# Top-four latent attention, then a ternary-weight gated feed-forward, with norms

A Trainium2 kernel in raw Bass, and a series of changes to it. Each change is traced through the code, then its result is given.

The kernel works through chunks of 512 tokens, four tiles of 128 rows, in bodies named "first", "second", "mid", "last" and "tail"; body `i` does attention for chunk `i` and the feed-forward of chunk `i - 1`. The PE multiplies into the PSUM tensors `ug` and `ring`. The ACT does exponentials, tanh, signs and the high fp16 halves, the Pool most low halves and the normalising, the DVE top-four selection, statistics and weight rounding, and the SP queue loads and transposes. During the first two bodies the feed-forward weights are rounded by the DVE (`rounded`) and turned into ternary fp16 by the ACT (`tern_ready`), piece by piece in `TERN_ORDER`. The engines are ordered against one another by explicit semaphores, most of whose awaited counts grow by a fixed amount per body.

## The inputs

The reference program's inputs, by name, type and shape:

~~~text
L0_attn_hidden_states: float32 [2, 2048, 512]
L0_attn_Wq: float32 [512, 512]
L0_attn_bq: float32 [512]
L0_attn_Wk: float32 [512, 512]
L0_attn_bk: float32 [512]
L0_attn_Wv: float32 [512, 512]
L0_attn_bv: float32 [512]
L0_attn_Wo: float32 [512, 512]
L0_attn_bo: float32 [512]
L0_attn_latent_keys: float32 [64, 512]
L0_ffn_W_up: float32 [2048, 512]
L0_ffn_W_gate: float32 [2048, 512]
L0_ffn_W_down: float32 [512, 2048]
~~~

## The kernel

This version passes the check below. Parts that the changes do not touch are left out, as marked.

~~~python
from contextlib import ExitStack
import concourse.bass as bass
from concourse import mybir
ALU = mybir.AluOpType
ACT = mybir.ActivationFunctionType
AX = mybir.AxisListType
F32 = mybir.dt.float32
F16 = mybir.dt.float16
U32 = mybir.dt.uint32
P = 128
D = 512
KD = D // P
H = 16
HD = D // H
NL = 64
TOPK = 4
E = 2048
NE = E // P
TT = 4
CH = TT * P
PADS = 8 - TOPK
LW = NL + PADS
EPS = 1e-5
QEPS = 1e-8
PAD = -3.0e38
HIT = -1.0e30
XS = 2.0 ** 11
WS = 2.0 ** 13
AS = 2.0 ** 5
PROJ = AS / (XS * WS)
PS = 2.0 ** 11
HS = 2.0 ** -26
TINY = 2.0 ** -99
NPIECE = 8
MAGIC = 1.5 * 2.0 ** 23
HT = CH // 2
LATL = KD * 2 * NL
LATV = H // 2 * HD
SMALL = LATL + LATV + 2 * KD
# ... lines 40 to 59 left out
def build(nc, x, Wq, Wv, Wo, small, bo, Wu, Wg, Wd, out):
    NCH = x.shape[0] * x.shape[1] // CH
    with ExitStack() as ctx:
        def sb(name, shape, dt=F32):
            return ctx.enter_context(nc.sbuf_tensor(name, shape, dt))
        def sem(name):
            return ctx.enter_context(nc.semaphore(name))
        TU = sb("TU", [P, KD * E], F16)
        TG = sb("TG", [P, KD * E], F16)
        TD = sb("TD", [P, NE * D], F16)
# ... lines 70 to 80 left out
        XT = sb("XT", [P, 2, KD, CH], F16)
# ... lines 82 to 84 left out
        PT = sb("PT", [P, 2, 8, CH], F16)
# ... lines 86 to 138 left out
        ug = ctx.enter_context(nc.psum_tensor("ug", [P, 4, CH], F32))
        ring = ctx.enter_context(nc.psum_tensor("ring", [P, 4, CH], F32))
        PER = {}
        def csem(name, n):
            PER[name] = n
            return sem(name)
# ... lines 145 to 153 left out
        kept, nby_saved = sem("kept"), sem("nby_saved")
        l_done, l_ready = sem("l_done"), sem("l_ready")
        top8, v8_ready, d4_ready, e4_ready = sem("top8"), sem("v8_ready"), sem("d4_ready"), sem("e4_ready")
        sum_ready, recip_ready = sem("sum_ready"), sem("recip_ready")
        replaced, shifted, e_ready = sem("replaced"), sem("shifted"), sem("e_ready")
        p_raw, p_ready = sem("p_raw"), sem("p_ready")
        p_hi, p_lo, p_t = sem("p_hi"), sem("p_lo"), sem("p_t")
        vw_done, a32_ready, a_hi, a_lo = sem("vw_done"), sem("a32_ready"), sem("a_hi"), sem("a_lo")
        wo_done, y_ready = sem("wo_done"), sem("y_ready")
        y_stats, y_mean, y_var, y_rstd = (sem(f"y_{n}") for n in ("stats", "mean", "var", "rstd"))
        x1_ready = sem("x1_ready")
        ln2_stats, ln2_mean, ln2_var, ln2_rstd, ln2_bias = (sem(f"ln2_{n}") for n in ("stats", "mean", "var", "rstd", "bias"))
        xn2_ready = sem("xn2_ready")
# ... lines 167 to 189 left out
        FREED = {"S": (tern_step, 2), "Q": (q32_ready, KD), "L": (l_ready, 8),
                 "VW": (a32_ready, KD), "WO": (y_ready, TT)}
        def wait(eng, s, c, per, n):
            v = c * per + max(n, 0)
            if not isinstance(v, int) or v > 0:
                eng.wait_ge(s, v)
        hT32 = hT[:, :, :, :].rearrange("p s e t -> p (s e t)").bitcast(F32)
        pt32 = PT[:, :, :, :].rearrange("p s j t -> p (s j t)").bitcast(F32)
        x1t32 = X1T[:, :, :, :].rearrange("p s k t -> p (s k t)").bitcast(F32)
        ugt32 = ugt[:, :, :].rearrange("p a b -> p (a b)")
        tu32, tg32, td32 = (T[:, :].bitcast(F32) for T in (TU, TG, TD))
        raw_q = x1[:, :, :].rearrange("p t d -> p (t d)")
        raw_v, raw_o = tg32[:, 0:2048], tg32[:, 2048:4096]
# ... lines 203 to 207 left out
        def piece(flat, q):
            return flat[:, 1024 * q:1024 * q + 1024]
# ... lines 210 to 217 left out
        ASUM_DVE = (0, 1)
        ASUM_ACT = (16, 17, 18, 19) + tuple(range(2, 16)) + tuple(range(20, 24))
        TERN_ORDER = (0, 8, 1, 9, 4, 12, 2, 10, 5, 13, 3, 11, 6, 14, 7, 15, 22, 23, 16, 17, 20, 21, 18, 19)
        def after_tern(*pieces):
            return max(TERN_ORDER.index(n) for n in pieces) + 1
        def matrix(n):
            w, q = n // NPIECE, n % NPIECE
            if w < 2:
                return (tu, tg)[w][:, :, 256 * q:256 * q + 256]
            return td[:, 2 * q:2 * q + 2, :]
        def source(n):
            w, q = n // NPIECE, n % NPIECE
            return stages[w][q].rearrange("p (k e) -> p k e", k=KD) if w < 2 else again_d[q].rearrange("p (j d) -> p j d", j=2)
# ... lines 231 to 233 left out
        def residual(is_last):
            return x_in if is_last else x1
        def split_buffers(kind, c, t):
            if kind == "first" and c == 0:
                return (qaT[t // 2][:, :, :].rearrange("p k t -> p (k t)").bitcast(F32)[:, (t % 2) * D:(t % 2 + 1) * D],
                        PT[:, 0, 2 * t:2 * t + 2, :].rearrange("p k t -> p (k t)"))
            if kind == "first":
                return Lb[:, t % 2, 0:D // NL, 0:NL], out_buf[t % 2].bitcast(F16)
            return xn[:, :], halves[:, t % 2, :]
        def prob_halves(kind, t):
            if kind == "first" and t == 1:
                return row[:, :, :].rearrange("p a d -> p (a d)").bitcast(F16).rearrange("p (s d) -> p s d", s=2)
            return halves[:, :, :]
        def wide(v, rows):
            return v.rearrange("p (a l) -> p a l", l=NL) if len(rows.shape) == 3 else v
        def half_cols(h):
            return slice(HT * h, HT * h + HT)
        def a32(kind, m, h):
            if kind == "first":
                return x1_kept[:, HT * (m % 2):HT * (m % 2) + HT]
            return p32[:, m % 2, :]
        def chunk(v, c):
            return v[c] if isinstance(c, int) else v[bass.ds(c, 1)].rearrange("a p t d -> (a p) t d")
        def down_bank(kind, t):
            if kind == "last" and t >= 2:
                return ring[:, plans["last"][("WO", 0, t - 2)][0], :]
            return ug[:, t, :]
        def guard_sums(g):
            return ring[:, 3, 2 * g:2 * g + 2]
        def weight_sum(w):
            return (ring[:, 3, 0:1], ring[:, 0, 0:1], ring[:, plans["second"][("S", 0, 0)][0], 0:1])[w]
        plans = {kind: ring_plan(kind) for kind in ("first", "second", "mid", "last", "tail")}
        def bodies(eng, body):
            body(0, "first", True, False, True)
            body(1, "second", True, True, True)
# ... lines 269 to 272 left out
        WSCALE = (0, 2, 3)
        POOL_LO = ("first", "second")
        block = ctx.enter_context(nc.Block())
        @block.sync
        def _(sp):
            def load_ffn(w, W, *pieces):
                for q in pieces:
                    sp.dma_start(stages[w][q], W[q]).then_inc(w_loaded[NPIECE * w + q], 16)
            def transpose_rows(dst, t, src, done):
                sp.dma_start_transpose(dst[:, :, :, t * P:(t + 1) * P].rearrange("p s k t -> p (s k) t"),
                                       src).then_inc(done, 16)
# ... lines 284 to 302 left out
            load_ffn(1, Wg, *range(NPIECE))
            sp.dma_start(bo_b[:, :], bo.rearrange("(a d) -> a d", a=1).broadcast_to([P, D])).then_inc(bo_loaded, 16)
            def body(i, kind, att, ffn, nxt):
                def s1(t):
# ... lines 307 to 311 left out
                def t2(c, t):
                    wait(sp, x1_lo, i + c, TT, t + 1)
                    sp.sem_inc(own_wait_sp, 1)
                    wait(sp, ug_done, i + c, NE, 0)
                    sp.sem_inc(own_wait_sp, 1)
                    if kind == "first" and t == 0:
                        sp.wait_ge(tern_ready, after_tern(0, 8))
                    transpose_rows(X1T, t, halves[:, t % 2, :], x1_t[t % 2])
                def pt(t):
                    wait(sp, p_lo, i, TT, t + 1)
                    sp.sem_inc(own_wait_sp, 1)
                    wait(sp, vw_done, i, KD, 0)
                    sp.sem_inc(own_wait_sp, 1)
                    sp.dma_start_transpose(PT[:, :, :, t * P:(t + 1) * P].rearrange("p s k t -> p (s k) t"),
                                           prob_halves(kind, t).rearrange("p s d -> p (s d)")).then_inc(p_t, 16)
                def out(t):
                    wait(sp, out_ready, i - 1, TT, t + 1)
                    sp.dma_start(chunk(ov, i - 1)[:, t, :], out_buf[t % 2]).then_inc(out_stored[t], 16)
                def reload(t):
                    if t == TT - 1:
                        wait(sp, kept, i - 1, 1, 1)
# ... lines 333 to 336 left out
                def down_piece(q, again=False):
                    sp.dma_start((again_d if again else stage_d)[q], Wd[q]).then_inc(w_loaded[2 * NPIECE + q], 16)
# ... lines 339 to 341 left out
                if kind == "first":
                    sp.wait_ge(wt_lo[0], KD)
                    for t in range(TT):
                        sp.dma_start(x1[:, t, :], xv[0, :, t, :]).then_inc(x_res_loaded[t], 16)
                    sp.wait_ge(asum_done, ASUM_ACT.index(19) + 1)
                    for t in range(TT):
                        pt(t)
# ... lines 349 to 399 left out
        def _(pe):
            def body(i, kind, att, ffn, nxt):
# ... lines 402 to 410 left out
                def total(dst, src, ready, n, done):
                    pe.wait_ge(ready, n)
                    pe.matmul(dst, ones[:, :], src, start=True, stop=True).then_inc(done, 1)
# ... lines 414 to 431 left out
                def q_half(m, h):
# ... lines 433 to 437 left out
                    project(0, ring[:, m, :], m, True, half_cols(h)).then_inc((qa_done, q_done)[h], 1)
                def logits(*tiles):
                    if kind != "first":
                        banks = {(t, b): ring[:, bank_of("L", 0, 2 * t + b), :] for t in tiles for b in range(2)}
# ... lines 442 to 451 left out
                    for g in range(KD):
                        if kind == "first":
                            wait(pe, qa_lo if 0 in tiles else q_lo, i, KD, g + 1)
                        elif 0 in tiles:
                            wait(pe, q_lo, i, KD, g + 1)
# ... lines 457 to 465 left out
                def v(m):
                    if kind == "first":
                        wait(pe, l_ready, i, 8, m + 1)
                        if m == 0:
                            pe.wait_ge(wt_lo[1], KD)
                        bank = ug[:, m, :]
                    else:
                        bank = ring[:, bank_of("VW", 0, m), :]
                    last = project(1, bank, m, False)
                    if m == KD - 1:
                        last.then_inc(v_read, 1)
                def weigh_half(h):
                    pe.wait_ge(*((latV_split[1], 1), (va32_ready, KD))[h])
                    wait(pe, p_t, i, 16 * TT, 32 * h + 32)
                    pe.sem_inc(own_wait_pe, 1)
                    for a in range(2):
                        for n, (b, c) in enumerate(((0, 0), (0, 1), (1, 0))):
                            for r in range(4):
                                for s in range(2):
                                    rows = slice(64 * s, 64 * s + 64)
                                    last = pe.matmul(ug[32 * r:32 * r + 32, 2 * a + s, half_cols(h)], latV[b][rows, 4 * a + r, :],
                                                     PT[rows, c, 4 * a + r, half_cols(h)], start=False, stop=(n == 2), skip_group_check=True)
                                    if n == 2 and r == 3:
                                        last.then_inc((va_done, vw_done)[h], 1)
                def weigh(a):
                    banks = [plan[("VW", 0, 2 * a + s)][0] for s in range(2)]
                    if a == 0:
                        wait(pe, p_t, i, 16 * TT, 16 * TT)
                        pe.sem_inc(own_wait_pe, 1)
                    for n, (b, c) in enumerate(((0, 0), (0, 1), (1, 0))):
                        for r in range(4):
                            for s in range(2):
                                rows = slice(64 * s, 64 * s + 64)
                                last = pe.matmul(ring[32 * r:32 * r + 32, banks[s], :], latV[b][rows, 4 * a + r, :],
                                                 PT[rows, c, 4 * a + r, :], start=False, stop=(n == 2), skip_group_check=True)
                                if n == 2 and r == 3:
                                    last.then_inc(vw_done, 1)
                def wo(t):
# ... lines 504 to 518 left out
                    last.then_inc(wo_done, 1)
                def upgate(e, half=None):
                    if kind == "second" and e == 0 and not half:
                        wait(pe, a32_ready, j, KD, KD)
# ... lines 523 to 530 left out
                    if not half:
                        wait(pe, h32_ready, j, NE, e - 1)
                    for s, w in ((0, tu), (1, tg)):
                        for k in range(KD):
# ... lines 535 to 539 left out
                def down(t, of=range(NE)):
                    wait(pe, h32_ready, j, NE, NE - 1 if t < 2 else NE)
                    if kind == "last" and t >= 2:
                        wait(pe, y_ready, i, TT, t - 1)
                    late = kind == "second" and t == 0
                    first, final = of[0] == 0, of[-1] == (7 if late else NE - 1)
                    for e in of:
                        if late and e % 2 == 0:
                            pe.wait_ge(tern_ready, after_tern(2 * NPIECE + e // 2))
                        if t == 0:
                            wait(pe, h_lo, j, NE, e + 1)
                        for a in range(2):
                            last = pe.matmul(down_bank(kind, t), hT[:, a, e, t * P:(t + 1) * P], td[:, e, :],
                                             start=(first and e == of[0] and a == 0), stop=(final and e == of[-1] and a == 1))
                    if final:
                        last.then_inc(dn_done, 1)
                if kind == "first":
                    pe.wait_ge(consts, 2)
                    total(guard_sums(0), mg[:, 0:2], mg_ready, 1, ma_ready)
                    for m in range(KD):
                        q_half(m, 0)
# ... lines 561 to 595 left out
                        total(ring[:, bank_of("S", 0, 0), 0:1], tot[:, 2:3], tot_ready, 3, tota_ready)
                    if att and e in logits_after:
                        logits(2 + logits_after.index(e))
                if att:
                    v(0)
                    v(1)
                    down(0, (*range(4), *range(8, NE), *range(4, 8)) if kind == "second" else range(NE))
                    down(1, range(NE if nxt else NE // 2))
                    v(2)
                    v(3)
                    weigh(0)
                    weigh(1)
                    if nxt:
# ... lines 609 to 621 left out
        def _(act):
            def body(i, kind, att, ffn, nxt):
                plan = plans[kind]
                j = i - 1
                def s1_rows(c, t):
# ... lines 627 to 640 left out
                    wait(act, xn1_ready, i + c, TT, t + 1)
                    if kind == "first" and c == 0:
                        pass
                    elif kind == "first" and t < 2:
                        wait(act, p_raw, i, TT, TT)
                    elif t < 2:
                        wait(act, p_t, i + c, 16 * TT, 0)
                    else:
                        wait(act, x_t[t % 2], i + c - 1, 32, 16)
                    act.activation(wide(half[:, 0:D], rows), rows, ACT.Copy).then_inc(x_hi, 1)
                def t2_rows(c, t):
                    wait(act, ln2_bias, i + c, TT, t + 1)
                    if t:
                        wait(act, x1_lo, i + c, TT, t)
                    elif kind == "first":
                        act.wait_ge(asum_done, ASUM_ACT.index(2 * NPIECE - 1) + 1)
                    elif nxt:
                        wait(act, x_lo, i + 1, TT, TT)
                    else:
                        wait(act, x1_lo, i - 1, TT, TT)
                    act.activation(xn[:, :], residual(kind == "last" and c == 0)[:, t, :], ACT.Identity, scale=rsx[:, t % 2:t % 2 + 1],
                                   bias=nbx[:, t % 2:t % 2 + 1]).then_inc(xn2_ready, 1)
                    wait(act, xn2_ready, i + c, TT, t + 1)
                    if t >= 2:
                        wait(act, x1_t[t % 2], i + c, 32, 16)
                    elif kind == "first":
                        wait(act, p_t, i, 16 * TT, 16 * TT)
                    elif nxt:
                        wait(act, x_t[t % 2], i, 32, 32)
                    else:
                        wait(act, p_t, i, 16 * TT, 16 * TT)
                    act.activation(halves[:, t % 2, 0:D], xn[:, :], ACT.Copy).then_inc(x1_hi, 1)
                def weights_hi(w):
                    act.wait_ge(scales, 1 if w == 0 else 2)
                    for k in range(KD):
                        act.activation(wT[w][0][:, k, :], (raw_q, raw_v, raw_o)[w][:, k * D:(k + 1) * D], ACT.Copy,
                                       scale=up[:, WSCALE[w]:WSCALE[w] + 1]).then_inc(wt_hi[w], 1)
                def latL_hi():
                    act.activation(latL[0][:, :, :].rearrange("p g c -> p (g c)"), latL_in, ACT.Copy, scale=up[:, 1:2]).then_inc(latL_split[0], 1)
                def latV_hi():
                    act.activation(latV[0][:, :, :].rearrange("p j d -> p (j d)"), latV_in, ACT.Copy, scale=up[:, 2:3]).then_inc(latV_split[0], 1)
                def abs_sum(n):
# ... lines 683 to 688 left out
                    act.activation(late_junk if n >= 20 else junk, stages[n // NPIECE][n % NPIECE], ACT.Abs,
                                   accum_out=asum[:, n:n + 1]).then_inc(asum_done, 1)
                def sign(n):
                    act.wait_ge(rounded, after_tern(n))
                    act.activation(matrix(n), source(n), ACT.Sign, bias=nmagic[:, 0:1]).then_inc(tern_ready, 1)
# ... lines 694 to 715 left out
                def q(m):
# ... lines 717 to 725 left out
                    act.activation(qaT[0][:, m, :], p32[:, m % 2, :], ACT.Copy).then_inc(q_hi, 1)
                def logits(*tiles):
                    for t in tiles:
                        for b in range(2):
# ... lines 730 to 739 left out
                def exp4(t):
                    wait(act, d4_ready, i, TT, t + 1)
                    act.activation(d4[:, t % 2, :, :], d4[:, t % 2, :, :], ACT.Exp).then_inc(e4_ready, 1)
                def exps(t):
                    wait(act, shifted, i, TT, t + 1)
                    act.activation(Lb[:, t % 2, :, 0:NL], Lb[:, t % 2, :, 0:NL], ACT.Exp).then_inc(e_ready, 1)
                def probs_hi(t):
                    wait(act, p_ready, i, TT, t + 1)
                    if kind == "first" and t == 1:
                        act.wait_ge(latV_split[1], 1)
                        wait(act, scales, 0, 1, 2)
                    elif t:
                        wait(act, p_t, i, 16 * TT, 16 * t)
                    for s in range(2):
                        if t == 0 and ffn:
                            wait(act, x1_t[s], i - 1, 32, 32)
                    act.activation(prob_halves(kind, t)[:, 0, :], Pb, ACT.Copy, scale=1.0 if kind in POOL_LO else PS).then_inc(p_hi, 1)
                def vw(m):
                    wait(act, vw_done, i, KD, m + 1)
# ... lines 759 to 767 left out
                def keep_residual():
                    wait(act, x1_ready, i, TT, 0)
                    wait(act, f_sum, j, TT, 0)
                    act.activation(x1_kept[:, :], x1[:, TT - 1, :], ACT.Copy).then_inc(kept, 1)
                def tanh(e):
                    wait(act, ug_done, j, NE, e + 1)
                    wait(act, h32_ready, j, NE, e - 1)
                    act.activation(ugt[:, e % 2, :], ug[:, 2 * (e % 2), :], ACT.Tanh, scale=cu[:, 0:1]).then_inc(tanh_ready, 1)
                def shift_residual(t):
                    act.wait_ge(xn2_ready, TT * NCH)
                    act.wait_ge(x1_lo, TT * NCH)
                    act.activation(x_in[:, t, :], x_in[:, t, :], ACT.Identity, bias=nby_last[:, t:t + 1]).then_inc(res_shifted, 1)
                def hidden_hi(e):
                    wait(act, h32_ready, j, NE, e + 1)
                    if e == 0:
                        wait(act, dn_done, j, TT, 0)
                    act.activation(hT[:, 0, e, :], ugt[:, 2 + e % 2, :], ACT.Copy).then_inc(h_hi, 1)
# ... lines 785 to 866 left out
                        if m < 2:
                            t2_rows(-1, 2 + m)
                if kind == "second":
                    sign(4)
                    sign(12)
                late = kind == "second"
                SIGN_AT = {0: (2,), 1: (10,), 2: (5, 13), 3: (3, 11), 4: (6,), 5: (14,), 6: (7, 15), 8: (22,), 9: (23,), 10: (16,), 11: (17,), 12: (20,), 13: (21,)}
                SUM_AT = {2: (4,), 3: (5,), 4: (6, 7)}
                exp4_at = (4, 7, 12) if late else (3, 6, 11, 15)
                exps_at = (6, 10, 15) if late else (5, 9, 13)
                probs_at = (9, 13) if late else (7, 11, 15)
                logits_at = (9, 13) if late else (7, 11)
                for e in range(NE):
                    if ffn:
                        tanh(e)
                        if e:
                            hidden_hi(e - 1)
                    if not att:
# ... lines 885 to 900 left out
                        probs_hi(probs_at.index(e))
                    if e in logits_at:
                        logits(2 + logits_at.index(e))
                if ffn:
                    hidden_hi(NE - 1)
                if late:
                    exp4(3)
                    sign(18)
                    probs_hi(2)
                    sign(19)
                if att:
                    exps(3)
                    probs_hi(3)
                if att and ffn:
                    f_rows(0)
                if nxt:
# ... lines 917 to 939 left out
        def _(pool):
            pool.memset(nh[:, :], -0.5).then_inc(consts, 1)
            pool.memset(nmagic[:, :], -MAGIC)
            pool.memset(ones[:, :], 1.0).then_inc(consts, 1)
            pool.memset(Lb[:, :, :, NL:LW], PAD).then_inc(padded, 1)
            pool.wait_ge(consts, 2)
            def rstd(dst, src, width, var_ready, c, per, n, done):
                wait(pool, var_ready, c, per, n)
                pool.tensor_tensor(dst, src, nh[:, 0:width], ALU.pow).then_inc(done, 1)
            def ln1_rstd_of(c):
                rstd(rs1[:, :], va1[:, :], TT, ln1_var, c, 1, 1, ln1_rstd)
            def x0_lo(t):
                pool.wait_ge(x_hi, t + 1)
                rows, half = split_buffers("first", 0, t)
                pool.tensor_tensor(half[:, D:2 * D], rows, half[:, 0:D], ALU.subtract).then_inc(x_lo, 1)
            def body(i, kind, att, ffn, nxt):
                j = i - 1
                def low_q(m):
                    wait(pool, q_hi, i, KD, m + 1)
                    pool.tensor_tensor(qaT[1][:, m, :], p32[:, m % 2, :], qaT[0][:, m, :], ALU.subtract).then_inc(q_lo, 1)
# ... lines 960 to 966 left out
                def low_a_half(m, h):
# ... lines 968 to 970 left out
                    pool.tensor_tensor(qaT[1][:, m, cols], a32(kind, m, h), qaT[0][:, m, cols], ALU.subtract).then_inc(lo, 1)
                def probs_lo(t):
                    wait(pool, p_hi, i, TT, t + 1)
                    half = prob_halves(kind, t)
                    pool.tensor_tensor(half[:, 1, :], Pb, half[:, 0, :], ALU.subtract).then_inc(p_lo, 1)
                def low_a(m):
                    wait(pool, a_hi, i, KD, m + 1)
                    pool.tensor_tensor(qaT[1][:, m, :], p32[:, m % 2, :], qaT[0][:, m, :], ALU.subtract).then_inc(a_lo, 1)
                def shift(t):
                    wait(pool, replaced, i, TT, t + 1)
                    buf = Lb[:, t % 2, :, 0:NL]
                    pool.tensor_tensor(buf, buf, v8[:, t % 2, :, 0:1].broadcast_to([P, H, NL]), ALU.subtract).then_inc(shifted, 1)
                def normalise(t):
                    wait(pool, recip_ready, i, TT, t + 1)
                    wait(pool, p_lo, i, TT, t)
                    factor = r4[:, t % 2, :]
                    if kind in POOL_LO:
                        factor = r4p[:, t % 2, :]
                        pool.tensor_scalar(factor, r4[:, t % 2, :], PS, None, ALU.mult).then_inc(recip_scaled, 1)
                        wait(pool, recip_scaled, i, TT, t + 1)
                    wait(pool, p_raw, i, TT, t + 1)
                    pool.tensor_tensor(Pb.rearrange("p (h l) -> p h l", h=H), Lb[:, t % 2, :, 0:NL],
                                       factor.rearrange("p (h a) -> p h a", a=1).broadcast_to([P, H, NL]),
                                       ALU.mult).then_inc(p_ready, 1)
                def hidden_lo(e):
                    wait(pool, h_hi, j, NE, e + 1)
                    pool.tensor_tensor(hT[:, 1, e, :], ugt[:, 2 + e % 2, :], hT[:, 0, e, :], ALU.subtract).then_inc(h_lo, 1)
                def rstd_y(t):
                    rstd(rsy[:, t % 2:t % 2 + 1], vay[:, t % 2:t % 2 + 1], 1, y_var, i, TT, t + 1, y_rstd)
                def rstd_x(c, t):
                    rstd(rsx[:, t % 2:t % 2 + 1], vax[:, t % 2:t % 2 + 1], 1, ln2_var, i + c, TT, t + 1, ln2_rstd)
                def f_out(t):
                    wait(pool, f_sum, j, TT, t + 1)
                    pool.tensor_tensor(out_buf[t % 2], out_buf[t % 2], residual(kind == "tail")[:, t, :],
                                       ALU.add).then_inc(out_ready, 1)
                def f_shift(t):
                    wait(pool, f_sum, j, TT, t + 1)
                    pool.tensor_tensor(out_buf[t % 2], out_buf[t % 2], nbf[:, t % 2:t % 2 + 1].broadcast_to([P, D]),
                                       ALU.add).then_inc(out_ready, 1)
                def s1_lo(c, t):
                    wait(pool, x_hi, i + c, TT, t + 1)
                    rows, half = split_buffers(kind, c, t)
                    pool.tensor_tensor(wide(half[:, D:2 * D], rows), rows, wide(half[:, 0:D], rows), ALU.subtract).then_inc(x_lo, 1)
                def rstd_f(t):
                    rstd(rsf[:, t % 2:t % 2 + 1], vaf[:, t % 2:t % 2 + 1], 1, f_var, j, TT, t + 1, f_rstd)
# ... lines 1016 to 1059 left out
                normalise_at = (7, 11) if late else (4, 8, 12)
                for e in range(NE):
                    if ffn:
                        hidden_lo(e)
                    if not att:
                        continue
                    if late and e in (9, 13):
                        probs_lo((9, 13).index(e))
                    if e in shift_at:
                        shift(shift_at.index(e))
                    if e in normalise_at:
                        normalise(normalise_at.index(e))
                if late:
                    normalise(2)
                    shift(3)
                    probs_lo(2)
                    normalise(3)
                if nxt:
                    ln1_rstd_of(i + 1)
                if att and not late:
                    normalise(3)
                if late:
                    probs_lo(3)
                if kind == "tail":
                    for t in range(TT):
                        rstd_f(t)
                    return
                if ffn:
                    rstd_f(0)
# ... lines 1089 to 1127 left out
        def _(dve):
            def maxima(src, loaded, col):
                dve.wait_ge(loaded, 16)
                dve.tensor_reduce(mx[:, col:col + 1], src, AX.X, ALU.max, apply_absolute_value=True).then_inc(mx_ready, 1)
            def powers(g):
                cols, one = slice(2 * g, 2 * g + 2), slice(g, g + 1)
                at = 6 * g
                dve.wait_ge(ma_ready, g + 1)
                dve.tensor_scalar(sc[:, cols], guard_sums(g), TINY, None, ALU.max).then_inc(sc_step, 1)
                dve.wait_ge(sc_step, at + 1)
                dve.tensor_scalar(sc[:, cols].bitcast(U32), sc[:, cols].bitcast(U32), 0x7F800000, None,
# ... lines 1139 to 1143 left out
                dve.tensor_scalar(up[:, cols], inv[:, cols], WS, None, ALU.mult)
                dve.tensor_scalar(upb[:, one], inv[:, 2 * g:2 * g + 1], AS, None, ALU.mult).then_inc(sc_step, 1)
                dve.tensor_scalar(clo[:, one], clo[:, one], (float(HD) ** -0.5, 1.0)[g] / (AS * WS), None, ALU.mult).then_inc(sc_step, 1)
                dve.wait_ge(sc_step, at + 6)
                dve.tensor_scalar((bqs, bvs)[g][:, :], (bqc, bvc)[g][:, :], upb[:, one], None, ALU.mult).then_inc(scales, 1)
            def abs_sum(n):
                dve.wait_ge(w_loaded[n], 16)
                dve.tensor_reduce(asum[:, n:n + 1], stages[n // NPIECE][n % NPIECE], AX.X, ALU.add, apply_absolute_value=True).then_inc(own_asum, 1)
            def tern_total(w):
                pieces = range(NPIECE * w, NPIECE * w + NPIECE)
                dve.wait_ge(asum_done, max(ASUM_ACT.index(n) + 1 for n in pieces if n in ASUM_ACT))
                if w == 0:
                    dve.wait_ge(own_asum, len(ASUM_DVE))
                dve.reduce_sum(tot[:, w:w + 1], asum[:, NPIECE * w:NPIECE * w + NPIECE], AX.X).then_inc(tot_ready, 1)
            def tern_scale_of(w):
                dve.wait_ge(tota_ready, w + 1)
                dve.tensor_scalar(sw[:, w:w + 1], weight_sum(w), 1.0 / (E * D), QEPS, ALU.mult, ALU.add).then_inc(tern_step, 1)
# ... lines 1161 to 1164 left out
                dve.wait_ge(tern_scale, w + 1)
            def round_to(n):
                w, src = n // NPIECE, (again_d if n >= 2 * NPIECE else stages[n // NPIECE])[n % NPIECE]
                if w == 2:
                    q = n % NPIECE
                    dve.wait_ge(w_loaded[n], 32 if q < 4 else 16)
                dve.tensor_scalar(src, src, iw[:, w:w + 1], MAGIC, ALU.mult, ALU.add).then_inc(rounded, 1)
            def ffn_scales():
                dve.tensor_tensor(cf[:, 0:1], sw[:, 0:1], sw[:, 1:2], ALU.mult).then_inc(tern_step, 1)
                dve.wait_ge(tern_step, 4)
# ... lines 1175 to 1179 left out
            def body(i, kind, att, ffn, nxt):
# ... lines 1181 to 1197 left out
                def ln1_biases(c):
                    wait(dve, ln1_rstd, i + c, 1, 1)
                    dve.scalar_tensor_tensor(out=nb1[:, :], in0=mv1[:, :, 0], scalar=-1.0, in1=rs1[:, :],
                                             op0=ALU.mult, op1=ALU.mult).then_inc(ln1_bias, 1)
                def s1_lo(c, t):
                    wait(dve, x_hi, i + c, TT, t + 1)
                    rows, half = split_buffers(kind, c, t)
                    dve.tensor_tensor(half[:, D:2 * D], rows, half[:, 0:D], ALU.subtract).then_inc(x_lo, 1)
# ... lines 1206 to 1221 left out
                def keep_bias():
                    dve.tensor_copy(nby_kept[:, :], nby[:, TT - 1:TT]).then_inc(nby_saved, 1)
                def t2_lo(c, t):
                    wait(dve, x1_hi, i + c, TT, t + 1)
                    dve.tensor_tensor(halves[:, t % 2, D:2 * D], xn[:, :], halves[:, t % 2, 0:D], ALU.subtract).then_inc(x1_lo, 1)
                def hidden(e):
                    wait(dve, tanh_ready, j, NE, e + 1)
                    dve.scalar_tensor_tensor(out=ugt[:, e % 2, :], in0=ugt[:, e % 2, :], scalar=1.0,
                                             in1=ug[:, 2 * (e % 2), :], op0=ALU.add, op1=ALU.mult).then_inc(t1_ready, 1)
                    wait(dve, t1_ready, j, NE, e + 1)
                    wait(dve, h_lo, j, NE, e - 1)
                    dve.scalar_tensor_tensor(out=ugt[:, 2 + e % 2, :], in0=ugt[:, e % 2, :], scalar=HS,
                                             in1=ug[:, 2 * (e % 2) + 1, :], op0=ALU.mult, op1=ALU.mult).then_inc(h32_ready, 1)
                def maxes(t, b):
                    wait(dve, l_ready, i, 8, 2 * t + b + 1)
                    if b == 0:
                        wait(dve, shifted, i, TT, t - 1)
                    dve.sem_inc(own_wait, 1)
                    for h in (8 * a + 4 * b + c for a in range(2) for c in range(4)):
                        last = dve.max(v8[:, t % 2, h, :], Lb[:, t % 2, h, 0:NL])
                    if b:
                        last.then_inc(top8, 1)
                def slots(t):
                    wait(dve, top8, i, TT, t + 1)
                    dve.memset(v8[:, t % 2, :, TOPK:8], PAD).then_inc(v8_ready, 1)
                    wait(dve, recip_ready, i, TT, t - 1)
                    dve.tensor_tensor(d4[:, t % 2, :, :], v8[:, t % 2, :, 0:TOPK],
                                      v8[:, t % 2, :, 0:1].broadcast_to([P, H, TOPK]), ALU.subtract).then_inc(d4_ready, 1)
                def replace(t, b):
                    wait(dve, v8_ready, i, TT, t + 1)
                    wait(dve, p_raw, i, TT, t)
                    if ffn and t == 0 and b == 0:
                        for o in (2, 3):
                            wait(dve, out_stored[o], j, 16, 0)
                    dve.sem_inc(own_wait, 1)
                    for h in range(8 * b, 8 * b + 8):
                        last = dve.match_replace(Lr[:, h, :], v8[:, t % 2, h, :], Lb[:, t % 2, h, :], HIT)
                    if b:
                        last.then_inc(replaced, 1)
                def sums(t):
                    wait(dve, e4_ready, i, TT, t + 1)
                    dve.tensor_reduce(s4[:, t % 2, :], d4[:, t % 2, :, :], AX.X, ALU.add).then_inc(sum_ready, 1)
                    wait(dve, sum_ready, i, TT, t + 1)
                    wait(dve, p_ready, i, TT, t - 1)
                    dve.reciprocal(r4[:, t % 2, :], s4[:, t % 2, :]).then_inc(recip_ready, 1)
                def select(t):
                    wait(dve, e_ready, i, TT, t + 1)
                    buf = Lb[:, t % 2, :, 0:NL]
                    dve.scalar_tensor_tensor(out=buf, in0=Lr[:, :, 0:NL], scalar=HIT, in1=buf,
                                             op0=ALU.is_equal, op1=ALU.mult).then_inc(p_raw, 1)
                def probs_lo(t):
                    wait(dve, p_hi, i, TT, t + 1)
                    dve.scalar_tensor_tensor(out=halves[:, 1, :], in0=Pb, scalar=PS, in1=halves[:, 0, :],
                                             op0=ALU.mult, op1=ALU.subtract).then_inc(p_lo, 1)
                def f_a(t):
                    s = t % 2
# ... lines 1278 to 1296 left out
                def f_centre(t):
                    s = t % 2
                    wait(dve, out_ready, j, TT, t - 1)
                    wait(dve, out_stored[(t + 2) % 4], j, 16, 16 if t >= 2 else 0)
                    dve.tensor_scalar(out_buf[s], down_bank(kind, t), mvf[:, s, 0:1], None, ALU.subtract).then_inc(f_bias, 1)
                def f_close(t):
                    s = t % 2
# ... lines 1304 to 1317 left out
                def y_a(t):
                    s = t % 2
                    wait(dve, wo_done, i, TT, t + 1)
                    if kind == "first" and t == 0:
                        dve.wait_ge(bo_loaded, 16)
                    wait(dve, x1_ready, i, TT, t - 1)
                    dve.scalar_tensor_tensor(out=row[:, s, :], in0=ring[:, plan[("WO", 0, t)][0], :], scalar=clo[:, 1:2],
                                             in1=bo_b[:, :], op0=ALU.mult, op1=ALU.add).then_inc(y_ready, 1)
# ... lines 1326 to 1330 left out
                    wait(dve, y_mean, i, TT, t + 1)
                    dve.tensor_scalar(vay[:, s:s + 1], mvy[:, s, 1:2], EPS, None, ALU.add).then_inc(y_var, 1)
                def y_b(t):
                    s = t % 2
# ... lines 1335 to 1339 left out
                    buf = residual(kind == "last")[:, t, :]
                    dve.scalar_tensor_tensor(out=buf, in0=row[:, s, :], scalar=rsy[:, s:s + 1], in1=buf, op0=ALU.mult, op1=ALU.add).then_inc(x1_ready, 1)
                    dve.tensor_scalar((nby_last if kind == "last" else nby)[:, t:t + 1], mvy[:, s, 0:1], rsy[:, s:s + 1], -1.0, ALU.mult, ALU.mult)
                    wait(dve, x1_ready, i, TT, t + 1)
                    dve.bn_stats(stx[:, s, :], buf).then_inc(ln2_stats, 1)
                    wait(dve, ln2_stats, i, TT, t + 1)
# ... lines 1346 to 1436 left out
                    round_to(10)
                    round_to(5)
                    round_to(13)
                    return
                late = kind == "second"
                if late:
                    AFTER = {0: [(round_to, 3)], 1: [(round_to, 11)], 2: [(round_to, 6), (maxes, 0, 0), (maxes, 0, 1)],
                             3: [(round_to, 14), (slots, 0), (replace, 0, 0)], 4: [(round_to, 7), (replace, 0, 1), (sums, 0)],
                             5: [(round_to, 15), (tern_total, 2), (maxes, 1, 0)], 6: [(maxes, 1, 1), (slots, 1), (select, 0)],
                             7: [(tern_scale_of, 2), (round_to, 22), (ffn_scales,), (replace, 1, 0)],
                             8: [(round_to, 23), (replace, 1, 1), (sums, 1)], 9: [(round_to, 16)],
                             10: [(round_to, 17), (select, 1), (maxes, 2, 0)], 11: [(round_to, 20), (maxes, 2, 1), (slots, 2)],
                             12: [(round_to, 21), (replace, 2, 0)], 13: [(replace, 2, 1), (sums, 2)],
                             14: [(maxes, 3, 0)], 15: [(maxes, 3, 1), (slots, 3), (select, 2)]}
                else:
                    AFTER = {0: [], 1: [(maxes, 0, 0), (maxes, 0, 1)],
                         2: [(slots, 0), (replace, 0, 0)], 3: [(replace, 0, 1), (sums, 0)],
                         4: [(maxes, 1, 0), (maxes, 1, 1)], 5: [(slots, 1), (select, 0)],
                         6: [(replace, 1, 0)], 7: [(replace, 1, 1), (sums, 1)],
                         8: [(probs_lo, 0), (maxes, 2, 0)], 9: [(maxes, 2, 1), (select, 1)],
# ... lines 1457 to 1462 left out
                    if nxt and e == 0:
                        keep_bias()
                    if att:
                        for f, *a in AFTER[e]:
                            f(*a)
                if late:
                    replace(3, 0)
                    round_to(18)
                    replace(3, 1)
                    round_to(19)
                    sums(3)
                    select(3)
                elif att:
                    probs_lo(2)
                if nxt:
                    ln1_stat(1)
# ... lines 1479 to 1533 left out
def _rows(w, k):
    return w.reshape(k, P, -1).transpose(1, 0, 2).reshape(P, -1)
def kernel(**inputs):
# ... lines 1537 to 1548 left out
    def pieces(w):
        return w.T.reshape(KD, P, NPIECE, E // NPIECE).transpose(2, 1, 0, 3).reshape(NPIECE, P, -1)
# ... lines 1551 to 1563 left out
    for name, a in laid.items():
        a = _np.ascontiguousarray(a)
        arrays[f"in_{name}"] = a
        args.append(nc.dram_tensor(f"in_{name}", a.shape, _mybir.dt.from_np(a.dtype), kind="ExternalInput").ap())
    shape = given["attn_hidden_states"].shape
    o = nc.dram_tensor("out_dram", shape, _mybir.dt.float32, kind="ExternalOutput").ap()
# ... lines 1570 to 1573 left out
~~~

## The check

Each version is built for the chip and then run in the instruction-level simulator with its race detector on. The run must end, and the outputs must be finite and agree with the reference within bounds. A version can fail by a data race (a PSUM bank conflict among them), a semaphore race, a deadlock, NaN or inf, wrong values, a read of memory that it has not written, or a refusal by the build. The simulator fills memory that was never written with NaN and refuses most reads of bytes that still belong to an earlier tile.

## Change 1, to the kernel above

~~~diff
--- before.py
+++ after.py
@@ -550,8 +550,8 @@
                             wait(pe, h_lo, j, NE, e + 1)
                         for a in range(2):
                             last = pe.matmul(down_bank(kind, t), hT[:, a, e, t * P:(t + 1) * P], td[:, e, :],
-                                             start=(first and e == of[0] and a == 0), stop=(final and e == of[-1] and a == 1))
-                    if final:
+                                             start=(e == 0 and a == 0), stop=(e == NE - 1 and a == 1))
+                    if NE - 1 in of:
                         last.then_inc(dn_done, 1)
                 if kind == "first":
                     pe.wait_ge(consts, 2)
@@ -599,7 +599,7 @@
                 if att:
                     v(0)
                     v(1)
-                    down(0, (*range(4), *range(8, NE), *range(4, 8)) if kind == "second" else range(NE))
+                    down(0)
                     down(1, range(NE if nxt else NE // 2))
                     v(2)
                     v(3)
~~~

The change makes `down(0)` take its pieces in natural order in every body and ties `start`, `stop` and `dn_done` to pieces 0 and `NE - 1`. Two things are to be checked: whether every `of` passed to `down` gives each bank one start, one stop and one `dn_done`, and whether each `tern_ready` wait covers its `td` piece and is met without later PE work.

`down(0)` takes `range(NE)`, each piece once: the start falls on `e == 0`, `a == 0`, the stop on `e == 15`, `a == 1`, and `NE - 1 in of` gives one `dn_done`. `down(1, range(NE if nxt else NE // 2))` runs 0 to 15 with one of each, or 0 to 7 with a start and neither stop nor increment. For an ascending run of consecutive pieces outside the second body's `down(0)`, `first and e == of[0]` meant `e == 0` and `final and e == of[-1]` meant `e == 15`, so such calls keep their flags.

`matrix(16 + q)` is `td[:, 2 * q:2 * q + 2, :]`. Even `e` awaits `after_tern(2 * NPIECE + e // 2)`: 19, 20, 23, 24, 21, 22, 17, 18. The `sign` calls follow `TERN_ORDER`, so count k covers its first k pieces.

Count 24 needs `sign(18)`, `probs_hi(2)` and `sign(19)`. Behind these stand `round_to(18)` and `round_to(19)`, which follow `replace(3, 0)` and `replace(3, 1)`, and `p_t` 96 from `pt(1)`, which asks `vw_done` 4 of the first body. None awaits this `down`, whose only increment is its last matmul's; the old order made the same eight waits ahead of that increment.

Verdict: it passes the check.

Result: the version passed the check.

## Change 2, to the kernel above

~~~diff
--- before.py
+++ after.py
@@ -870,12 +870,12 @@
                     sign(4)
                     sign(12)
                 late = kind == "second"
-                SIGN_AT = {0: (2,), 1: (10,), 2: (5, 13), 3: (3, 11), 4: (6,), 5: (14,), 6: (7, 15), 8: (22,), 9: (23,), 10: (16,), 11: (17,), 12: (20,), 13: (21,)}
+                SIGN_AT = {0: (2,), 1: (10,), 2: (5, 13), 3: (3, 11), 4: (6,), 5: (14,), 8: (22, 23), 9: (16, 17), 11: (7, 15), 12: (20, 21), 14: (18,)}
                 SUM_AT = {2: (4,), 3: (5,), 4: (6, 7)}
-                exp4_at = (4, 7, 12) if late else (3, 6, 11, 15)
+                exp4_at = (4, 9, 13) if late else (3, 6, 11, 15)
                 exps_at = (6, 10, 15) if late else (5, 9, 13)
-                probs_at = (9, 13) if late else (7, 11, 15)
-                logits_at = (9, 13) if late else (7, 11)
+                probs_at = (9, 14) if late else (7, 11, 15)
+                logits_at = (9, 14) if late else (7, 11)
                 for e in range(NE):
                     if ffn:
                         tanh(e)
~~~

The change regroups the ACT's `sign` calls in `SIGN_AT`, adds `sign(18)` there, and moves `exp4`, `probs_hi` and `logits` to other steps of the "second" body. Two things are to be checked: whether each `rounded` count that `sign` awaits is reached by the DVE before it needs a later `tanh`, and whether each `tern_ready` count still names the matrix pieces its waiters read.

The DVE's `AFTER` puts `round_to(16)` in step 9 and `round_to(17)` in step 10, counts 19 and 20 of `TERN_ORDER`. The new `SIGN_AT` puts `sign(16)` and `sign(17)` both in ACT step 9, and `sign(17)` waits for `rounded` 20. In DVE step 10 `hidden(10)` comes first and waits for `tanh_ready` 11. That is `tanh(10)`, which opens ACT step 10, behind all of step 9.

The ACT therefore stays in step 9 for `rounded` 20, the DVE cannot pass `hidden(10)` to give it, and `tanh(10)` is never issued. `h32_ready` cannot pass 10, the increments of `hidden(0)` to `hidden(9)`, so the PE stops as well: `upgate(12)` waits for 11. The circle is closed whatever the order inside step 9.

For `tern_ready`, `sign(18)` now runs in step 14 and again after the loop, taking counts 23 and 24. `sign(19)` would be 25, while `down(0)` awaits 24 for piece 19. That second fault lies behind all the `upgate` calls, so the circle is met first.

Verdict: it deadlocks.

Result: the version deadlocked.

~~~text
DeadlockException: Deadlock detected!
simulate(): machine quiescent with 43 timeline(s) still parked — deadlock:
  core 0 I-1308: parked on DeviceAcquire { device: Engine { engine: PE, component: WAIT_STAGE }, role: OTHER, parts: DeviceParts { mask: 65535, mode: 0 } }
  core 0 I-1308: parked on SemWait { wait: SyncWait { sync_type: semaphore, id: 170, ant_name: Some("h32_ready"), wait_mode: sem_ge_imm, wait_value: Some(11), wait_reg: None }, receive_overhead_ns: 29 }
  core 0 I-1309: parked on DeviceAcquire { device: Engine { engine: PE, component: WAIT_STAGE }, role: OTHER, parts: DeviceParts { mask: 65535, mode: 0 } }
  core 0 I-1310: parked on DeviceAcquire { device: Engine { engine: PE, component: WAIT_STAGE }, role: OTHER, parts: DeviceParts { mask: 65535, mode: 0 } }
[cut]
~~~

## Change 3, to the kernel above

~~~diff
--- before.py
+++ after.py
@@ -241,7 +241,7 @@
                 return Lb[:, t % 2, 0:D // NL, 0:NL], out_buf[t % 2].bitcast(F16)
             return xn[:, :], halves[:, t % 2, :]
         def prob_halves(kind, t):
-            if kind == "first" and t == 1:
+            if (kind == "first" and t == 1) or (kind == "second" and t % 2):
                 return row[:, :, :].rearrange("p a d -> p (a d)").bitcast(F16).rearrange("p (s d) -> p s d", s=2)
             return halves[:, :, :]
         def wide(v, rows):
@@ -748,6 +748,10 @@
                     if kind == "first" and t == 1:
                         act.wait_ge(latV_split[1], 1)
                         wait(act, scales, 0, 1, 2)
+                    elif kind == "second" and t == 1:
+                        wait(act, x1_ready, i, TT, 0)
+                    elif kind == "second" and t:
+                        wait(act, p_t, i, 16 * TT, 16 * t - 16)
                     elif t:
                         wait(act, p_t, i, 16 * TT, 16 * t)
                     for s in range(2):
@@ -905,8 +909,8 @@
                     hidden_hi(NE - 1)
                 if late:
                     exp4(3)
+                    probs_hi(2)
                     sign(18)
-                    probs_hi(2)
                     sign(19)
                 if att:
                     exps(3)
@@ -1071,15 +1075,14 @@
                         normalise(normalise_at.index(e))
                 if late:
                     normalise(2)
+                    probs_lo(2)
                     shift(3)
-                    probs_lo(2)
                     normalise(3)
+                    probs_lo(3)
                 if nxt:
                     ln1_rstd_of(i + 1)
                 if att and not late:
                     normalise(3)
-                if late:
-                    probs_lo(3)
                 if kind == "tail":
                     for t in range(TT):
                         rstd_f(t)
@@ -1444,8 +1447,8 @@
                              3: [(round_to, 14), (slots, 0), (replace, 0, 0)], 4: [(round_to, 7), (replace, 0, 1), (sums, 0)],
                              5: [(round_to, 15), (tern_total, 2), (maxes, 1, 0)], 6: [(maxes, 1, 1), (slots, 1), (select, 0)],
                              7: [(tern_scale_of, 2), (round_to, 22), (ffn_scales,), (replace, 1, 0)],
-                             8: [(round_to, 23), (replace, 1, 1), (sums, 1)], 9: [(round_to, 16)],
-                             10: [(round_to, 17), (select, 1), (maxes, 2, 0)], 11: [(round_to, 20), (maxes, 2, 1), (slots, 2)],
+                             8: [(round_to, 23), (replace, 1, 1), (sums, 1)], 9: [(round_to, 16), (maxes, 2, 0)],
+                             10: [(round_to, 17), (maxes, 2, 1), (slots, 2)], 11: [(select, 1), (round_to, 20)],
                              12: [(round_to, 21), (replace, 2, 0)], 13: [(replace, 2, 1), (sums, 2)],
                              14: [(maxes, 3, 0)], 15: [(maxes, 3, 1), (slots, 3), (select, 2)]}
                 else:
~~~

The change puts the odd tiles' probability halves of the "second" body in `row`, relaxes the waits in `probs_hi`, and reorders some ACT, Pool and DVE steps. Two things are to be checked: whether `row` has no reader left when `probs_hi(1)` passes its `x1_ready` wait, and whether the lower `p_t` counts prove that the transpose reading the buffer about to be overwritten has finished.

In the first body `y_b` reads `row[:, s, :]` in the instruction that increments `x1_ready`, once per tile. `probs_hi(1)` of the second body waits for `1 * TT + 0 = 4`, so all four of those reads are over. `y_a` of the second body writes `row` again only after `wo_done` 5, behind `weigh`, which awaits all of `p_t`. This place holds.

`probs_hi(2)` overwrites `halves`, which `pt(0)` reads, and now waits for `p_t` at `64 + 32 - 16 = 80`. `probs_hi(1)` no longer waits on `p_t`, so `probs_lo(1)` can bring `p_lo` to 6 and let the SP issue `pt(1)` while `pt(0)` is in flight. `probs_hi(2)` needs `p_ready` 7, and `normalise(2)` awaits that same `p_lo` 6, so nothing keeps `pt(1)` out.

The Trainium skill, "DMA: Bandwidth & Descriptors", says a DMA's increments arrive engine by engine, and that two DMAs in flight on one semaphore can satisfy a wait before the first has landed. On top of 64, ten from `pt(0)` and six from `pt(1)` make 80. The ACT may then overwrite `halves` under `pt(0)`, so the wait does not prove that `pt(0)` has finished.

Verdict: it fails with a semaphore race.

Result: the version failed with a semaphore race.

~~~text
SemaphoreRace: Activation (I-4289) waits for semaphore $145 p_t >= 80, which can be met by SP (I-171) (incremented it to 80) and also by SP (I-179) (incremented it to 96): on hardware the wait may pass after either.
~~~

## Change 4, to the kernel above

~~~diff
--- before.py
+++ after.py
@@ -157,7 +157,7 @@
         sum_ready, recip_ready = sem("sum_ready"), sem("recip_ready")
         replaced, shifted, e_ready = sem("replaced"), sem("shifted"), sem("e_ready")
         p_raw, p_ready = sem("p_raw"), sem("p_ready")
-        p_hi, p_lo, p_t = sem("p_hi"), sem("p_lo"), sem("p_t")
+        p_hi, p_lo, p_t = sem("p_hi"), sem("p_lo"), [sem(f"p_t{s}") for s in range(2)]
         vw_done, a32_ready, a_hi, a_lo = sem("vw_done"), sem("a32_ready"), sem("a_hi"), sem("a_lo")
         wo_done, y_ready = sem("wo_done"), sem("y_ready")
         y_stats, y_mean, y_var, y_rstd = (sem(f"y_{n}") for n in ("stats", "mean", "var", "rstd"))
@@ -193,6 +193,9 @@
             v = c * per + max(n, 0)
             if not isinstance(v, int) or v > 0:
                 eng.wait_ge(s, v)
+        def wait_p(eng, c, tiles):
+            for s in range(2):
+                wait(eng, p_t[s], c, 32, 16 * ((tiles + 1 - s) // 2))
         hT32 = hT[:, :, :, :].rearrange("p s e t -> p (s e t)").bitcast(F32)
         pt32 = PT[:, :, :, :].rearrange("p s j t -> p (s j t)").bitcast(F32)
         x1t32 = X1T[:, :, :, :].rearrange("p s k t -> p (s k t)").bitcast(F32)
@@ -241,7 +244,7 @@
                 return Lb[:, t % 2, 0:D // NL, 0:NL], out_buf[t % 2].bitcast(F16)
             return xn[:, :], halves[:, t % 2, :]
         def prob_halves(kind, t):
-            if kind == "first" and t == 1:
+            if (kind == "first" and t == 1) or (kind == "second" and t % 2):
                 return row[:, :, :].rearrange("p a d -> p (a d)").bitcast(F16).rearrange("p (s d) -> p s d", s=2)
             return halves[:, :, :]
         def wide(v, rows):
@@ -323,7 +326,7 @@
                     wait(sp, vw_done, i, KD, 0)
                     sp.sem_inc(own_wait_sp, 1)
                     sp.dma_start_transpose(PT[:, :, :, t * P:(t + 1) * P].rearrange("p s k t -> p (s k) t"),
-                                           prob_halves(kind, t).rearrange("p s d -> p (s d)")).then_inc(p_t, 16)
+                                           prob_halves(kind, t).rearrange("p s d -> p (s d)")).then_inc(p_t[t % 2], 16)
                 def out(t):
                     wait(sp, out_ready, i - 1, TT, t + 1)
                     sp.dma_start(chunk(ov, i - 1)[:, t, :], out_buf[t % 2]).then_inc(out_stored[t], 16)
@@ -476,7 +479,7 @@
                         last.then_inc(v_read, 1)
                 def weigh_half(h):
                     pe.wait_ge(*((latV_split[1], 1), (va32_ready, KD))[h])
-                    wait(pe, p_t, i, 16 * TT, 32 * h + 32)
+                    wait_p(pe, i, 2 * h + 2)
                     pe.sem_inc(own_wait_pe, 1)
                     for a in range(2):
                         for n, (b, c) in enumerate(((0, 0), (0, 1), (1, 0))):
@@ -490,7 +493,7 @@
                 def weigh(a):
                     banks = [plan[("VW", 0, 2 * a + s)][0] for s in range(2)]
                     if a == 0:
-                        wait(pe, p_t, i, 16 * TT, 16 * TT)
+                        wait_p(pe, i, TT)
                         pe.sem_inc(own_wait_pe, 1)
                     for n, (b, c) in enumerate(((0, 0), (0, 1), (1, 0))):
                         for r in range(4):
@@ -644,7 +647,7 @@
                     elif kind == "first" and t < 2:
                         wait(act, p_raw, i, TT, TT)
                     elif t < 2:
-                        wait(act, p_t, i + c, 16 * TT, 0)
+                        wait_p(act, i + c, 0)
                     else:
                         wait(act, x_t[t % 2], i + c - 1, 32, 16)
                     act.activation(wide(half[:, 0:D], rows), rows, ACT.Copy).then_inc(x_hi, 1)
@@ -664,11 +667,11 @@
                     if t >= 2:
                         wait(act, x1_t[t % 2], i + c, 32, 16)
                     elif kind == "first":
-                        wait(act, p_t, i, 16 * TT, 16 * TT)
+                        wait_p(act, i, TT)
                     elif nxt:
                         wait(act, x_t[t % 2], i, 32, 32)
                     else:
-                        wait(act, p_t, i, 16 * TT, 16 * TT)
+                        wait_p(act, i, TT)
                     act.activation(halves[:, t % 2, 0:D], xn[:, :], ACT.Copy).then_inc(x1_hi, 1)
                 def weights_hi(w):
                     act.wait_ge(scales, 1 if w == 0 else 2)
@@ -748,8 +751,12 @@
                     if kind == "first" and t == 1:
                         act.wait_ge(latV_split[1], 1)
                         wait(act, scales, 0, 1, 2)
+                    elif kind == "second" and t == 1:
+                        wait(act, x1_ready, i, TT, 0)
+                    elif kind == "second" and t:
+                        wait(act, p_t[t % 2], i, 32, 16)
                     elif t:
-                        wait(act, p_t, i, 16 * TT, 16 * t)
+                        wait_p(act, i, t)
                     for s in range(2):
                         if t == 0 and ffn:
                             wait(act, x1_t[s], i - 1, 32, 32)
@@ -905,8 +912,8 @@
                     hidden_hi(NE - 1)
                 if late:
                     exp4(3)
+                    probs_hi(2)
                     sign(18)
-                    probs_hi(2)
                     sign(19)
                 if att:
                     exps(3)
@@ -1063,8 +1070,8 @@
                         hidden_lo(e)
                     if not att:
                         continue
-                    if late and e in (9, 13):
-                        probs_lo((9, 13).index(e))
+                    if late and e in (9, 14):
+                        probs_lo((9, 14).index(e))
                     if e in shift_at:
                         shift(shift_at.index(e))
                     if e in normalise_at:
@@ -1444,8 +1451,8 @@
                              3: [(round_to, 14), (slots, 0), (replace, 0, 0)], 4: [(round_to, 7), (replace, 0, 1), (sums, 0)],
                              5: [(round_to, 15), (tern_total, 2), (maxes, 1, 0)], 6: [(maxes, 1, 1), (slots, 1), (select, 0)],
                              7: [(tern_scale_of, 2), (round_to, 22), (ffn_scales,), (replace, 1, 0)],
-                             8: [(round_to, 23), (replace, 1, 1), (sums, 1)], 9: [(round_to, 16)],
-                             10: [(round_to, 17), (select, 1), (maxes, 2, 0)], 11: [(round_to, 20), (maxes, 2, 1), (slots, 2)],
+                             8: [(round_to, 23), (replace, 1, 1), (sums, 1)], 9: [(round_to, 16), (maxes, 2, 0)],
+                             10: [(round_to, 17), (maxes, 2, 1), (slots, 2)], 11: [(select, 1), (round_to, 20)],
                              12: [(round_to, 21), (replace, 2, 0)], 13: [(replace, 2, 1), (sums, 2)],
                              14: [(maxes, 3, 0)], 15: [(maxes, 3, 1), (slots, 3), (select, 2)]}
                 else:
~~~

The change splits `p_t` into two semaphores by tile parity, puts the "second" body's odd probability halves in `row`, and moves some ACT, Pool and DVE steps. Two things are to be checked: whether every wait on `p_t[s]`, direct or through `wait_p`, proves that the transposes it stands for have landed, and whether `row` is free of earlier readers when `probs_hi(1)` writes it.

Even tiles increment `p_t[0]` and odd tiles `p_t[1]`, 32 each per body. `wait_p` adds 16 and 16 for two tiles, 32 and 16 for three, 32 and 32 for four: exactly the transposes of tiles below `tiles`. `pt(2)` needs `p_lo` 7 and so `probs_hi(2)`, which in the second body waits for `p_t[0]` 48, all of `pt(0)`. `pt(3)` likewise follows `p_t[1]` 48. In the other bodies `probs_hi(2)` and `probs_hi(3)` wait through `wait_p(act, i, t)` for all tiles below `t`. `pt(0)` needs `vw_done` 4, behind `weigh_half(1)` and `wait_p(pe, i, 2 * h + 2)`, which asks 32 and 32. No two transposes of one parity are in flight, so each count has one source.

`probs_hi(1)` waits for `x1_ready` 4, and each `y_b` of the first body reads `row` in the instruction giving that count. `probs_hi(3)` reuses `row` after `pt(1)` landed; `y_a` rewrites it after `wo_done`, behind `wait_p(pe, i, TT)`.

`probs_hi(2)`, now ahead of `sign(18)`, needs `p_ready` 7 from `normalise(2)`, behind `select(2)` in DVE step 15 and `probs_lo(1)` in Pool step 14; neither awaits the moved `sign`. In the DVE, `maxes(2, 0)` in step 9 takes its logits from ACT step 9 and `select(1)` in step 11 its exponentials from ACT step 10, so neither needs a later ACT step.

Verdict: it passes the check.

Result: the version passed the check.
